# A change to a kernel

A Trainium2 kernel in raw Bass. Each change is traced through the code before it is run; then its result is given, and at the end why.

## The inputs

From the reference program:

~~~python
kernel_name = 'mk_seq_preln_d1_jaxref_r4_b1bb38'
~~~

The reference program's inputs, by name, type and shape:

~~~text
L0_attn_q_x: float32 [4, 2048, 256]
L0_attn_ln1_w: float32 [256]
L0_attn_ln1_b: float32 [256]
L0_attn_wq: float32 [256, 256]
L0_attn_bq: float32 [256]
L0_attn_wk: float32 [256, 256]
L0_attn_bk: float32 [256]
L0_attn_wv: float32 [256, 256]
L0_attn_bv: float32 [256]
L0_attn_wo: float32 [256, 256]
L0_attn_bo: float32 [256]
L0_attn_ln2_w: float32 [256]
L0_attn_ln2_b: float32 [256]
L0_attn_fc_w: float32 [256, 1024]
L0_attn_fc_b: float32 [1024]
L0_attn_proj_w: float32 [1024, 256]
L0_attn_proj_b: float32 [256]
L0_ffn_gate_w: float32 [8, 256]
L0_ffn_gate_b: float32 [8]
L0_ffn_expert_w: float32 [8, 256, 256]
L0_ffn_expert_b: float32 [8, 256]
~~~

## The kernel

This version passes the check below. Parts that the changes do not touch are left out, as marked.

~~~python
import numpy as np
from contextlib import ExitStack
import concourse.bass as bass
from concourse import mybir
BATCH, SEQ, D = 4, 2048, 256
H, HD = 16, 16
MLP = 4 * D
E = 8
TOP = 2
P = 128
NC = D // P
NM = MLP // P
T = 512
SUB = T // P
TILES = BATCH * SEQ // T
PER_BATCH = SEQ // T
RING = 4
XRING = 4
X2RING = 2
SLOTS = 4
NQ = 4
QT = T // NQ
TB = 4
TA = 2 * TB
GG = QT // TA
RG = 4
ROUNDS = GG // RG
K_PARTS, Q_PARTS = (0, 0, 1), (0, 1, 0)
KP = HD * len(K_PARTS)
TERMS = tuple(zip(K_PARTS, Q_PARTS))
EPS = 1e-5
DEN_EPS = 1e-6
LAG = {"L": 0, "DS": 0, "D1": 0, "X": 0, "D2": 0, "QK": 1, "VL": 1, "VT": 1, "B0": 1, "B9": 1, "Y": 2, "N": 2, "A2": 2, "R": 2,
       "H": 2, "J7": 3, "JA": 3, "XS": 4, "J2": 4, "Z": 4, "E": 4, "F1": 7, "F3": 7, "FX": 7, "XL": 7, "F2": 7}
FULL = ["L", "XS", "M1", "J2", "Y", "M2", "DS", "M3", "Z", "D1", "M4", "VL", "XL", "QK", "X", "E", "J7", "F1", "N", "D2", "A2", "F3",
        "FX", "R", "VT", "F2", "B0", "H", "B9", "JA"]
HEAD = ["L", "XS", "M1", "J2", "Y", "M2", "DS", "M3", "Z", "D1", "M4", "VL", "XL", "QK", "E", "X", "J7", "G", "N", "D2", "F1", "A2",
        "F3", "FX", "R", "VT", "F2", "B0", "H", "B9", "JA"]
def of_round(r):
    return "BC" if r[0] == "M" else r[0], int(r[1]) - 1
def rounds(name):
    out = {}
    for r in range(ROUNDS):
        c, b = {
            "pq_full0": (1, 0), "pq_free0": (1, 0), "pq_full1": (1, 0), "pq_free1": (1, 0), "rest_ready": (2, 0),
            "pt_free0": (0, r % 2 == 0), "pt_free1": (0, r % 2 == 1), "am_used": (0, 1),
            "ps_full0": (0, 2 * (r < ROUNDS - 1)), "ps_free0": (0, 2 * (r < ROUNDS - 1)),
            "ps_full1": (0, 2 * (r < ROUNDS - 1)), "ps_free1": (0, 2 * (r < ROUNDS - 1)),
            "nd_out": (0, 16 * (r == ROUNDS - 1)), "num_in": (0, 48 * (r == ROUNDS - 1)),
        }[name]
        out.update({f"B{r + 1}": int(b), f"C{r + 1}": c, f"M{r + 1}": int(b) + c})
    return out
INC = {
    "pt_full0": {"P": 1, "X": 1, "D2": 1, "VT": 1, "H": 1, "F2": 1, "G": 1},
    "pt_free0": {"P": 1, "X": 1, "D2": 1, "VT": 1, "H": 1, "F2": 1, "G": 1, **rounds("pt_free0")},
    "pt_full1": {"X": 1, "D2": 1, "VT": 1, "H": 1, "F2": 1},
    "pt_free1": {"X": 1, "D2": 1, "VT": 1, "H": 1, "F2": 1, **rounds("pt_free1")},
    "pq_full0": {"D2": 1, "F1": 1, "F3": 1, **rounds("pq_full0")},
    "pq_free0": {"D2": 1, "F1": 1, "F3": 1, **rounds("pq_free0")},
    "pq_full1": {"D2": 1, "F1": 1, "F3": 1, **rounds("pq_full1")},
    "pq_free1": {"D2": 1, "F1": 1, "F3": 1, **rounds("pq_free1")},
    "am_used": rounds("am_used"),
    "ps_full0": {"B0": 1, "B9": 1, "D2": 1, "A2": 1, "E": 1, "VT": 1, **rounds("ps_full0")},
    "ps_free0": {"B0": 1, "B9": 1, "D2": 1, "A2": 1, "E": 1, "VT": 1, **rounds("ps_free0")},
    "ps_full1": {"B0": 1, "B9": 1, "D2": 1, "A2": 1, "E": 1, "VT": 1, **rounds("ps_full1")},
    "ps_free1": {"B0": 1, "B9": 1, "D2": 1, "A2": 1, "E": 1, "VT": 1, **rounds("ps_free1")},
    "pj_full0": {"J7": 1}, "pj_free0": {"JA": 1}, "pj_full1": {"J7": 1}, "pj_free1": {"JA": 1},
    "x_in": {"L": 16},
    "x2_out": {"XS": 16}, "x2_in": {"XL": 16},
    "var_ready": {"DS": 1, "A2": 1}, "rstd_ready": {"DS": 1, "A2": 1},
    "varz_ready": {"J2": 1}, "rstdz_ready": {"J2": 1},
    "xhat_ready": {"D1": 1},
    "f_ready": {"D2": 2 * NC}, "hi_ready": {"D2": 2 * NC}, "lo_ready": {"D2": 2 * NC},
    "q_out": {"D2": 64}, "k_out": {"D2": 64}, "v_out": {"D2": 16},
    "q_in": {"QK": 64}, "k_in": {"QK": 64}, "v_in": {"VL": 16 * NQ},
    "nd_out": rounds("nd_out"), "num_in": rounds("num_in"),
    "attnT_ready": {"N": 1},
# ... lines 78 to 89 left out
class Place:
    def __init__(self, stage, i, base, rates):
        self.stage, self.i, self.base, self.rates = stage, i, base, rates
        self.t = i - LAG[stage] if stage in LAG else None
    def at(self, name, more=0):
        value = self.base.get(name, 0) + more
        for index, rate in self.rates:
            if rate.get(name, 0):
                value = index * rate[name] + value
        return value
def total(stages):
    out = {}
    for name, by in INC.items():
        out[name] = sum(by.get(s, 0) for s in stages)
    return out
def plus(a, b, times=1):
    return {k: a.get(k, 0) + times * b.get(k, 0) for k in INC}
def walk(eng, run):
    base = total(["P"])
    def stages(names, i, rates):
        nonlocal base
        for s in names:
            run(Place(s, i, base, rates))
            base = plus(base, total([s]))
    def loop(lo, hi, names):
        nonlocal base
        rate = total(names)
        at = base
        with eng.Fori(0, hi - lo) as k:
            stages(names, k + lo, [(k, rate)])
        base = plus(at, rate, hi - lo)
    first = ["L", "DS", "D1", "X", "D2"]
    second = ["QK", "VL", "VT", "B0", "B9"]
    late = ["XS", "J2", "Z", "E"]
    last = ["XL", "F1", "F3", "FX", "F2"]
    def without(names, *out):
        return [s for s in names if s not in out]
    stages(["L", "DS", "D1", "X", "D2"], 0, [])
    stages(["L", "DS", "D1", "VL", "QK", "X", "D2", "WS", "VT", "B0", "B9"], 1, [])
    stages([s.replace("M", "B") for s in without(FULL, "J7", "JA", *late, *last)], 2, [])
    stages(without(FULL, *late, *last), 3, [])
    loop(4, 7, without(FULL, *last))
    at, rate, head = base, total(FULL), total(HEAD)
    epoch = plus(head, rate, PER_BATCH - 1)
    with eng.Fori(0, 2) as e:
        stages(HEAD, e * PER_BATCH + 7, [(e, epoch)])
        with eng.Fori(0, PER_BATCH - 1) as k:
            stages(FULL, e * PER_BATCH + k + 8, [(e, epoch), (k, rate)])
# ... lines 138 to 144 left out
def build(nc, x, wqkv, wo, fcw, pjw, gw, ew, eb, cols, rows, ident_d, mask_d, out):
    f32 = mybir.dt.float32
    f32r = mybir.dt.float32r
    ALU = mybir.AluOpType
    ACT = mybir.ActivationFunctionType
    AX = mybir.AxisListType.X
    ctx = ExitStack()
    with ctx:
        def sb(name, shape, dt=f32):
            return ctx.enter_context(nc.sbuf_tensor(name, shape, dt))
        def sem(name):
            return ctx.enter_context(nc.semaphore(name))
        w_qkv = sb("w_qkv", [P, 3, NC, D])
# ... lines 158 to 163 left out
        NCOL = 4 * NC + 3 * NC + NM
        col = sb("col", [P, NCOL])
        ln1w, ln1b, ln2w, ln2b = (col[:, NC * n:NC * (n + 1)] for n in range(4))
        b_qkv = col[:, 8:8 + 3 * NC]
        b_fc = col[:, 8 + 3 * NC:8 + 3 * NC + NM]
        row = sb("row", [P, 2 * D + 2 * E])
        ident = sb("ident", [P, P])
        mask = sb("mask", [P, P])
        mhalf = sb("mhalf", [P, 2 * SUB])
        x_sb = sb("x_sb", [P, XRING, SUB, D])
# ... lines 174 to 176 left out
        w_fc32 = zT[:, 2:4].rearrange("p r c t -> p (r c t)").rearrange("p (c m) -> p c m", c=NC)
# ... lines 178 to 204 left out
        vb = sb("vb", [P, NQ * GG, 2 * HD])
# ... lines 206 to 209 left out
        vd = ot
# ... lines 211 to 223 left out
        choice_i = ctx.enter_context(nc.sbuf_tensor("choice_i", [P, 4], mybir.dt.int32))
        pt = [ctx.enter_context(nc.psum_tensor(f"pt{n}", [P, 512], f32)) for n in range(2)]
        pq = [ctx.enter_context(nc.psum_tensor(f"pq{n}", [P, 512], f32)) for n in range(2)]
        ps = [ctx.enter_context(nc.psum_tensor(f"ps{n}", [P, 512], f32)) for n in range(2)]
        pj = [ctx.enter_context(nc.psum_tensor(f"pj{n}", [P, 512], f32)) for n in range(2)]
        qk_dram = [nc.dram_tensor(f"scratch_{n}", (len(TERMS), 2, 2, D, QT), f32, kind="Internal").ap() for n in "qk"]
        x2_dram = nc.dram_tensor("scratch_x2", (TILES, P, SUB, D), f32, kind="Internal").ap()
        v_dram = nc.dram_tensor("scratch_v", (D, T), f32, kind="Internal").ap()
        nd_dram = nc.dram_tensor("scratch_nd", (NQ, 2 * HD, H, QT), f32, kind="Internal").ap()
        S = {name: sem(name) for name in INC}
        w_in = [sem(f"w_in{n}") for n in range(9)]
        fold_done = sem("fold_done")
        const_done = sem("const_done")
        split_done = sem("split_done")
        x_t = x.rearrange("(n s p) d -> n p s d", s=SUB, p=P)
        out_t = out.rearrange("(n s p) d -> n p s d", s=SUB, p=P)
        block = ctx.enter_context(nc.Block())
        held = sem("held")
        def waiter(eng, own=False):
            def wait(name, value):
                if not isinstance(value, int) or value > 0:
                    eng.wait_ge(S[name], value)
                    if own and not isinstance(value, int):
                        eng.sem_inc(held, 1)
            return wait
        def qk_bank(j):
            return (ps[j], f"ps_full{j}") if j < NC else (pt[j - NC], f"pt_full{j - NC}")
        def vt_bank(u):
            return (pt[u], f"pt_full{u}") if u < 2 else (ps[u - 2], f"ps_full{u - 2}")
        def more_chosen(eng):
            return eng.value_load(choice_i[0:1, TOP:TOP + 1], min_val=0, max_val=1)
        @block.sync
        def _(sp):
            wait = waiter(sp, own=True)
            for n, (dst, src) in enumerate([
                (ident[:, :], ident_d), (col[:, :], cols), (w_qkv[:, :, :, :], wqkv), (row[:, :], rows),
                (mask[:, :], mask_d), (w_fc32, fcw), (w_o32, wo), (w_pj32, pjw),
                (w_g[:, :, :], gw),
            ]):
                sp.dma_start(dst, src).then_inc(w_in[n], 16)
            def run(p):
                at = p.at
                if p.stage == "L":
                    for u in range(2):
                        wait(f"pj_free{u}", at(f"pj_free{u}"))
                    sp.dma_start(x_sb[:, p.t % XRING], x_t[p.t]).then_inc(S["x_in"], 16)
                if p.stage == "XS":
                    for u in range(2):
                        wait(f"pj_free{u}", at(f"pj_free{u}"))
                    sp.dma_start(x2_dram[p.t], x2_sb[:, p.t % X2RING]).then_inc(S["x2_out"], 16)
                if p.stage == "XL":
                    wait("x2_out", at("x2_out"))
                    wait("out_stored", at("out_stored"))
                    sp.dma_start(out_sb[:, :, :], x2_dram[p.t]).then_inc(S["x2_in"], 16)
                if p.stage == "D2":
                    for n, c in enumerate("qk"):
                        wait(f"{c}_in", at(f"{c}_in"))
                        for m in range(NC):
# ... lines 282 to 284 left out
                            for (lo, hi), src in ((both, part), (again, part[:, 0:NQ])):
                                dst = qk_dram[n][lo:hi].rearrange("w f q (c p) t -> c p (w f q) t", p=P)[m]
                                sp.dma_start(dst, src).then_inc(S[f"{c}_out"], 16)
                if p.stage == "VL":
                    wait("v_out", at("v_out"))
                    wait("nd_out", at("nd_out"))
                    if isinstance(p.t, int) and p.t == 0:
                        sp.wait_ge(const_done, 4)
                    for j in range(NQ):
                        src = v_dram.rearrange("(h d) (j t) -> j d h t", d=HD, j=NQ)
                        sp.dma_start(vd[32 * j:32 * j + HD], src[j]).then_inc(S["v_in"], 16)
                if p.stage == "QK":
                    for b in range(2):
                        wait(f"ps_full{b}", at(f"ps_full{b}"))
                    for n, c, dst in ((0, "q", qd), (1, "k", kd)):
                        wait(f"{c}_out", at(f"{c}_out"))
                        for f in range(2):
                            for q in range(2):
                                sp.dma_start(dst[64 * f:64 * f + KP, q].bitcast(f32),
                                             qk_dram[n][:, f, q].rearrange("w (d h) t -> w d (h t)", h=H)
                                             ).then_inc(S[f"{c}_in"], 16)
                if p.stage in ("B4", "M4"):
                    wait("pt_free0", at("pt_free0"))
                    wait("pt_free1", at("pt_free1", 1))
                    sp.dma_start(nd_dram.rearrange("j e h t -> (j e) (h t)"), ot[:, :, :].rearrange("p h t -> p (h t)")
                                 ).then_inc(S["nd_out"], 16)
                    wait("attnT_ready", at("attnT_ready"))
                    wait("nd_out", at("nd_out", 16))
                    for c, dst in ((0, num[:, 0]), (1, num[:, 1]), (2, den)):
                        src = nd_dram[:, P // H * c:P // H * (c + 1)].rearrange("j e h t -> (e h) j t")
                        sp.dma_start(dst.rearrange("p (j t) -> p j t", j=NQ), src).then_inc(S["num_in"], 16)
                if p.stage == "FX":
                    wait("choice_ready", at("choice_ready"))
                    more = more_chosen(sp)
                    with sp.If(more > 0):
                        with sp.Fori(0, E) as e:
                            sp.wait_ge(S["x_sum"], at("x_sum", 2 * e))
                            sp.sem_inc(held, 1)
                            sp.dma_start(w_x, ew[:, e]).then_inc(S["xw_in"], 16)
                            sp.dma_start(b_e[:, TOP], eb[:, e]).then_inc(S["xw_in"], 16)
                    with sp.Else():
                        sp.sem_inc(S["xw_in"], 32 * E)
                if p.stage == "F2":
                    for u in range(2):
                        wait(f"pt_free{u}", at(f"pt_free{u}", 1))
                    sp.dma_start(out_t[p.t], out_sb[:, :, :]).then_inc(S["out_stored"], 16)
            walk(sp, run)
            sp.wait_ge(S["out_stored"], 16 * (TILES + 1))
        @block.gpsimd
        def _(pool):
            wait = waiter(pool)
            nc.gpsimd.memset(mhalf[:, :], -0.5).then_inc(const_done, 1)
            nc.gpsimd.memset(vd[:, :, :], 0.0).then_inc(const_done, 1)
            nc.gpsimd.memset(vb[:, :, :], 1.0).then_inc(const_done, 1)
            nc.gpsimd.memset(held_act[:, :], 0.0).then_inc(const_done, 1)
            nc.gpsimd.memset(zero[:, :], 0.0).then_inc(const_done, 1)
            for j in range(NQ):
                nc.gpsimd.memset(den_eps[32 * j:32 * (j + 1)], DEN_EPS).then_inc(const_done, 1)
                pool.wait_ge(const_done, 6 + 2 * j)
                nc.gpsimd.memset(den_eps[32 * j:32 * j + HD], 0.0).then_inc(const_done, 1)
            pool.wait_ge(const_done, 5 + 2 * NQ)
            pool.wait_ge(w_in[3], 16)
            pool.sem_inc(S["s_ready"], 1)
            pool.sem_inc(S["acc_ready"], 1)
            pool.sem_inc(S["out_stored"], 16)
            for name in ("x_mm", "x_ge", "x_sum"):
                pool.sem_inc(S[name], 1)
            pool.sem_inc(S["xw_in"], 16)
            pool.sem_inc(S["chosen_in"], 16)
            def rows_of(lo):
                return row[:, lo:lo + D].unsqueeze(1).broadcast_to([P, SUB, D])
            def run(p):
                at = p.at
                if p.stage == "DS":
                    wait("var_ready", at("var_ready", 1))
                    nc.gpsimd.tensor_tensor(rs1[:, p.t % RING], var2[:, :, :],
                                            mhalf[:, :].rearrange("p (a s) -> p a s", a=2), ALU.pow).then_inc(S["rstd_ready"], 1)
                if p.stage == "Y":
                    wait("y_ready", at("y_ready", 1))
                    nc.gpsimd.tensor_tensor(x1[:, :, :], x1[:, :, :], rows_of(0), ALU.add).then_inc(S["yb_ready"], 1)
                    slot = x_sb[:, p.t % XRING]
                    nc.gpsimd.tensor_tensor(slot, slot, rows_of(D), ALU.add).then_inc(S["pool_chain"], 1)
                if p.stage == "A2":
                    slot = x_sb[:, p.t % XRING]
                    wait("var_ready", at("var_ready", 1))
                    nc.gpsimd.tensor_tensor(rs[:, :], var2[:, 0], mhalf[:, 0:SUB], ALU.pow).then_inc(S["rstd_ready"], 1)
                    for b in range(2):
                        wait(f"ps_free{b}", at(f"ps_free{b}", 1))
                    wait("pool_chain", at("pool_chain"))
                    pool.sem_inc(held, 1)
                    nc.gpsimd.tensor_tensor(slot, slot, x1[:, :, :], ALU.add).then_inc(S["s_ready"], 1)
                if p.stage == "J2":
                    wait("varz_ready", at("varz_ready", 1))
                    nc.gpsimd.tensor_tensor(rsz[:, :], varz[:, :], mhalf[:, 0:SUB], ALU.pow).then_inc(S["rstdz_ready"], 1)
            walk(pool, run)
        @block.scalar
        def _(act):
            wait = waiter(act)
            act.wait_ge(fold_done, 1)
            act.wait_ge(const_done, 5 + 2 * NQ)
            def run(p):
                at = p.at
                if p.stage == "X":
                    wait("rest_ready", at("rest_ready"))
                    wait("acc_ready", at("acc_ready"))
                    for c in range(NC):
                        wait(f"pt_full{c}", at(f"pt_full{c}", 1))
                        nc.scalar.activation(xhT[:, c], pt[c][:, :], ACT.Identity).then_inc(S[f"pt_free{c}"], 1)
                if p.stage == "D2":
                    nc.scalar.activation(held_act[:, 1:2], held_act[:, 0:1], ACT.Exp)
                    wait("acc_ready", at("acc_ready"))
                    wait("v_out", at("v_out"))
                    for m in range(NC):
                        wait(f"pq_full{m}", at(f"pq_full{m}", 1))
                        nc.scalar.activation(feat_v[:, m], pq[m][:, :], ACT.Identity,
                                             bias=b_qkv[:, 2 * NC + m:2 * NC + m + 1]).then_inc(S[f"pq_free{m}"], 1)
                    wait("v_in", at("v_in"))
                    for m in range(NC):
                        wait(f"pq_free{m}", at(f"pq_free{m}", 1))
                    act.dma_start(v_dram.rearrange("(c p) t -> p c t", p=P), feat_v[:, :, :]).then_inc(S["v_out"], 16)
                    wait("am_used", at("am_used"))
                    def rounded(j):
                        wait("f_ready", at("f_ready", j + 1))
                        src = (fq, fk)[j // NC][:, j % NC]
                        nc.scalar.activation(hidden[:, j, 0], src, ACT.Identity).then_inc(S["hi_ready"], 1)
                    for j in range(2 * NC):
                        bank, full = qk_bank(j)
                        wait(full, at(full, 1))
                        wait("f_ready", at("f_ready", max(j - 1, 0)))
                        nc.scalar.activation(expb[:, j % 2], bank[:, :], ACT.Exp, bias=b_qkv[:, j:j + 1])
                        nc.scalar.activation(relub[:, j % 2], bank[:, :], ACT.Relu,
                                             bias=b_qkv[:, j:j + 1]).then_inc(S[full.replace("full", "free")], 1)
                        if j:
                            rounded(j - 1)
                    rounded(2 * NC - 1)
                if p.stage == "VT":
                    for u in range(4):
                        bank, full = vt_bank(u)
                        wait(full, at(full, 1))
                        src = bank[:, :].rearrange("p (g j e) -> p j g e", g=4, j=NQ)[:, :, :, 0:HD]
                        dst = vb[:, :, :].rearrange("p (j g) e -> p j g e", j=NQ)[:, :, 4 * u:4 * u + 4, 0:HD]
                        nc.scalar.activation(dst, src, ACT.Identity).then_inc(S[full.replace("full", "free")], 1)
                if p.stage == "H":
                    for c in range(NC):
                        wait(f"pt_full{c}", at(f"pt_full{c}", 1))
                        nc.scalar.activation(hT[:, 0, c], pt[c][:, :], ACT.Identity).then_inc(S["h_round"], 1)
                if p.stage[0] in "BCM" and p.stage not in ("B0", "B9"):
                    parts, r = of_round(p.stage)
                    for u in range(2):
                        if "C" in parts:
                            m = 2 * r + u
                            wait(f"pq_full{u}", at(f"pq_full{u}", 1))
                            if m == 0:
                                wait("acc_ready", at("acc_ready"))
                                wait("q_out", at("q_out"))
                                wait("k_out", at("k_out"))
                            wait("rest_ready", at("rest_ready", u - 1 if r else 0))
                            nc.scalar.activation(gelub[:, u], pq[u][:, :], ACT.Gelu, bias=b_fc[:, m:m + 1])
                            nc.scalar.activation(hidden[:, m % SLOTS, 0], pq[u][:, :], ACT.Gelu,
                                                 bias=b_fc[:, m:m + 1]).then_inc(S[f"pq_free{u}"], 1)
                        if "B" in parts and u == 0:
                            wait("am_used", at("am_used", 1))
                            dst = ot[:, :, :].rearrange("p h (a g) -> p g (h a)", g=GG)
                            src = pt[r % 2][:, :].rearrange("p (g a) -> p g a", g=RG)
                            nc.scalar.activation(dst[:, RG * r:RG * (r + 1)], src, ACT.Identity,
                                                 bias=den_eps[:, :]).then_inc(S[f"pt_free{r % 2}"], 1)
                if p.stage == "E":
                    for c in range(NC):
                        wait(f"ps_full{c}", at(f"ps_full{c}", 1))
                        nc.scalar.activation(zT[:, p.t % RING, c], ps[c][:, :], ACT.Identity,
                                             accum_out=pooled[:, c, bass.ds(p.t % RING, 1)]).then_inc(S[f"ps_free{c}"], 1)
# ... lines 456 to 485 left out
                                act.wait_ge(S["x_mm"], at("x_mm", 2 * e + m + 1))
                                nc.scalar.activation(ge[:, m], pq[m][:, :], ACT.Gelu,
                                                     bias=b_e[:, TOP, m:m + 1]).then_inc(S["x_ge"], 1)
                    with act.Else():
                        act.sem_inc(S["x_ge"], 2 * E)
            walk(act, run)
        @block.vector
        def _(dve):
            wait = waiter(dve)
            dve.wait_ge(w_in[1], 16)
            dve.wait_ge(S["pt_full0"], 1)
            nc.vector.tensor_tensor(col[:, 8:8 + 3 * NC + NM], col[:, 8:8 + 3 * NC + NM],
                                    pt[0][:, 0:3 * NC + NM], ALU.add).then_inc(S["pt_free0"], 1)
            for n in range(3):
                for c in range(NC):
                    nc.vector.tensor_scalar(w_qkv[:, n, c], w_qkv[:, n, c], ln1w[:, c:c + 1], None, ALU.mult)
            for c in range(NC):
                last = nc.vector.tensor_scalar(w_fc32[:, c], w_fc32[:, c], ln2w[:, c:c + 1], None, ALU.mult)
            last.then_inc(fold_done, 1)
            dve.wait_ge(w_in[3], 16)
            dve.wait_ge(w_in[4], 16)
            dve.wait_ge(const_done, 4)
            def run(p):
                at = p.at
                links = [0]
                def link(ins):
                    links[0] += 1
                    ins.then_inc(S["dve_chain"], 1)
                    wait("dve_chain", at("dve_chain", links[0]))
                def transposed():
                    wait("pt_full0", at("pt_full0"))
                    wait("pt_full1", at("pt_full1"))
                def hold():
                    nc.vector.memset(held_at[:, :], 0.0)
                def stats(src, into):
                    hold()
                    for s in range(SUB):
                        last = nc.vector.bn_stats(stat[:, s], src[:, s])
                    link(last)
                    hold()
                    for s in range(SUB):
                        last = nc.vector.bn_aggr(into[:, s], stat[:, s])
                    link(last)
                def normed(dst, src, mean, rstd):
                    for s in range(SUB):
                        last = nc.vector.tensor_scalar(dst[:, s], src[:, s], mean(s), rstd(s), ALU.subtract, ALU.mult)
                    return last
                if p.stage in ("DS", "D1", "Y"):
                    slot = p.t % XRING
                    m1 = mv1[:, p.t % RING]
                    r1 = rs1[:, p.t % RING]
                if p.stage == "DS":
                    wait("x_in", at("x_in"))
                    stats(x_sb[:, slot], mv)
                    nc.vector.tensor_copy(m1, mv[:, :, :])
                    nc.vector.tensor_scalar(var2[:, 0], mv[:, :, 1], 1.0 + EPS, EPS * EPS, ALU.mult, ALU.add)
                    nc.vector.tensor_scalar(var2[:, 1], mv[:, :, 1], EPS, None, ALU.add).then_inc(S["var_ready"], 1)
                if p.stage == "D1":
                    wait("rstd_ready", at("rstd_ready"))
                    transposed()
                    wait("lo_ready", at("lo_ready"))
                    normed(xhat, x_sb[:, slot], lambda s: m1[:, s, 0:1], lambda s: r1[:, 0, s:s + 1]).then_inc(S["xhat_ready"], 1)
                if p.stage == "WS":
                    dve.wait_ge(fold_done, 1)
                    dve.wait_ge(w_in[6], 16)
                    dve.wait_ge(w_in[7], 16)
                    for n, (w, w32) in enumerate(((w_o, w_o32), (w_fc, w_fc32), (w_pj, w_pj32))):
                        nc.vector.tensor_copy(w[:, 0], w32).then_inc(split_done, 1)
                        dve.wait_ge(split_done, 2 * n + 1)
                        nc.vector.tensor_tensor(w[:, 1], w32, w[:, 0].bitcast(f32), ALU.subtract).then_inc(split_done, 1)
                if p.stage == "D2":
                    def rest(j):
                        wait("hi_ready", at("hi_ready", j + 1))
                        src = (fq, fk)[j // NC][:, j % NC]
                        nc.vector.tensor_tensor(hidden[:, j, 1], src, hidden[:, j, 0].bitcast(f32),
                                                ALU.subtract).then_inc(S["lo_ready"], 1)
                    for j in range(2 * NC):
                        _, full = qk_bank(j)
                        free = full.replace("full", "free")
                        wait(free, at(free, 1))
                        nc.vector.scalar_tensor_tensor((fq, fk)[j // NC][:, j % NC], expb[:, j % 2], 1.0, relub[:, j % 2],
                                                       ALU.min, ALU.add).then_inc(S["f_ready"], 1)
                        if j:
                            rest(j - 1)
                    rest(2 * NC - 1)
                def masked(h, k):
                    for b in range(2):
                        wait(f"ps_full{b}", at(f"ps_full{b}", k))
                        nc.vector.tensor_tensor(am[:, 2 * b + h].rearrange("p (g n) -> p g n", n=P),
                                                ps[b][:, :].rearrange("p (g n) -> p g n", n=P),
                                                mask[:, :].unsqueeze(1).broadcast_to([P, RG, P]),
                                                ALU.mult).then_inc(S[f"ps_free{b}"], 1)
                if p.stage == "B0":
                    wait("f_ready", at("f_ready"))
# ... lines 580 to 592 left out
                if p.stage == "H":
                    for c in range(NC):
                        wait("h_round", at("h_round", c + 1))
                        nc.vector.tensor_tensor(hT[:, 1, c], pt[c][:, :], hT[:, 0, c].bitcast(f32),
                                                ALU.subtract).then_inc(S[f"pt_free{c}"], 1)
                if p.stage == "N":
                    wait("num_in", at("num_in"))
# ... lines 600 to 603 left out
                if p.stage == "Y":
                    wait("s_ready", at("s_ready"))
                    wait("h_ready", at("h_ready"))
                    normed(x1, x_sb[:, slot], lambda s: m1[:, s, 0:1], lambda s: r1[:, 1, s:s + 1]).then_inc(S["y_ready"], 1)
                if p.stage == "A2":
                    wait("yb_ready", at("yb_ready"))
# ... lines 610 to 641 left out
                if p.stage == "G":
# ... lines 643 to 649 left out
                    link(nc.vector.scalar_tensor_tensor(g8[:, LOGIT], pt[0][:, 0:E], 1.0 / SEQ, row[:, 2 * D:2 * D + E],
                                                        ALU.mult, ALU.add))
                    nc.vector.memset(held_at[:, :], 0.0).then_inc(S["pt_free0"], 1)
                    link(nc.vector.max(g8[:, TOP8], g8[:, LOGIT]))
                    nc.vector.tensor_scalar(g8[:, SHIFTED], g8[:, LOGIT], g8[:, TOP8, 0:1], None,
# ... lines 655 to 677 left out
                if p.stage == "F1":
                    wait("gate_ready", at("gate_ready"))
                    for m in range(NC):
                        wait(f"pq_free{m}", at(f"pq_free{m}", 1))
                        nc.vector.tensor_scalar(acc[:, m], ge[:, m], gtop[:, 0:1], None, ALU.mult).then_inc(S["acc_ready"], 1)
                if p.stage == "F3":
                    for m in range(NC):
                        wait(f"pq_free{m}", at(f"pq_free{m}", 1))
                        wait("acc_ready", at("acc_ready", m))
                        nc.vector.scalar_tensor_tensor(acc[:, m], ge3[:, m], gtop[:, 1:2], acc[:, m],
                                                       ALU.mult, ALU.add).then_inc(S["acc_ready"], 1)
                if p.stage == "FX":
                    more = more_chosen(dve)
                    with dve.If(more > 0):
                        with dve.Fori(0, E) as e:
                            for m in range(NC):
                                dve.wait_ge(S["x_ge"], at("x_ge", 2 * e + m + 1))
                                nc.vector.scalar_tensor_tensor(acc[:, m], ge[:, m], g8[:, REST, bass.ds(e, 1)], acc[:, m],
                                                               ALU.mult, ALU.add).then_inc(S["x_sum"], 1)
                    with dve.Else():
                        dve.sem_inc(S["x_sum"], 2 * E)
                if p.stage == "F2":
                    wait("x2_in", at("x2_in"))
                    for u in range(2):
                        wait(f"pt_full{u}", at(f"pt_full{u}", 1))
                        o = out_sb[:, 2 * u:2 * u + 2]
                        nc.vector.tensor_tensor(o, pt[u][:, :].rearrange("p (s d) -> p s d", d=D), o,
                                                ALU.add).then_inc(S[f"pt_free{u}"], 1)
            walk(dve, run)
        @block.tensor
        def _(pe):
            wait = waiter(pe)
            for n in (0, 1, 2, 5):
                pe.wait_ge(w_in[n], 16)
            for n in range(3 * NC + NM):
                for c in range(NC):
                    if n < 3 * NC:
                        w, b = w_qkv[:, n // NC, c, P * (n % NC):P * (n % NC + 1)], ln1b[:, c:c + 1]
                    else:
                        w, b = w_fc32[:, c, P * (n - 3 * NC):P * (n - 3 * NC + 1)], ln2b[:, c:c + 1]
                    last = nc.tensor.matmul(pt[0][:, n:n + 1], w, b, start=(c == 0), stop=(c == NC - 1))
            last.then_inc(S["pt_full0"], 1)
            pe.wait_ge(fold_done, 1)
            for n in range(6, 9):
                pe.wait_ge(w_in[n], 16)
            def run(p):
                at = p.at
                def bank_q(n, k):
                    wait(f"pq_free{n}", at(f"pq_free{n}", k))
                def transposed(bank, src, c):
                    for s in range(SUB):
                        last = nc.tensor.transpose(bank[:, P * s:P * (s + 1)], src[:, s, P * c:P * (c + 1)], ident[:, :])
                    return last
                def transposes(src):
                    for c in range(NC):
                        wait(f"pt_free{c}", at(f"pt_free{c}"))
                        transposed(pt[c], src, c).then_inc(S[f"pt_full{c}"], 1)
                def expert(w, m):
                    for c in range(NC):
                        last = nc.tensor.matmul(pq[m][:, :], w[:, c, P * m:P * (m + 1)], zT[:, p.t % RING, c],
                                                start=(c == 0), stop=(c == NC - 1))
                    return last
                def copied(k):
                    for c in range(2):
                        wait(f"pt_free{c}", at(f"pt_free{c}", k))
                if p.stage == "X":
                    wait("xhat_ready", at("xhat_ready"))
                    transposes(xhat)
                if p.stage == "D2":
                    copied(0)
                    for j in (4, 5, 0, 1, 2, 3):
                        bank, full = (pq[j % 2], f"pq_full{j % 2}") if j >= 2 * NC else qk_bank(j)
                        free = full.replace("full", "free")
                        wait(free, at(free))
                        for c in range(NC):
                            last = nc.tensor.matmul(bank[:, :], w_qkv[:, j // NC, c, P * (j % NC):P * (j % NC + 1)],
                                                    xhT[:, c], start=(c == 0), stop=(c == NC - 1))
                        last.then_inc(S[full], 1)
                if p.stage == "VT":
                    wait("v_in", at("v_in"))
                    for u in range(4):
                        bank, full = vt_bank(u)
                        free = full.replace("full", "free")
                        wait(free, at(free))
                        for g in range(4):
                            last = nc.tensor.transpose(bank[:, P * g:P * (g + 1)],
                                                       vd[:, :, :].rearrange("p h t -> p (h t)")[:, 4 * u + g::GG], ident[:, :])
                        last.then_inc(S[full], 1)
                def scores(r, h):
                    def group(src, j, g):
                        return src[64 * (j // 2):64 * (j // 2) + KP, j % 2, RG * r + g::GG]
                    for g in range(RG):
                        for j in (h, h + 2):
                            last = nc.tensor.matmul(ps[j // 2][:, P * g:P * (g + 1)], group(kd, j, g), group(qd, j, g),
                                                    start=True, stop=True)
                            if g == RG - 1:
                                last.then_inc(S[f"ps_full{j // 2}"], 1)
                def weighted(r):
                    for g in range(RG):
                        for j in range(NQ):
                            last = nc.tensor.matmul(pt[r % 2][32 * j:32 * j + 32, P * g:P * (g + 1)], vb[:, GG * j + RG * r + g],
                                                    am[:, j, P * g:P * (g + 1)], start=True, stop=True)
                    last.then_inc(S["am_used"], 1)
# ... lines 781 to 794 left out
                def up(m):
                    bank_q(m % 2, 0)
                    if m == 0:
                        wait("h_round", at("h_round"))
                        copied(0)
                    order = [(a, b, c) for a, cb in ((0, (0, 1)), (1, (0,))) for c in range(NC) for b in cb]
                    for n, (a, b, c) in enumerate(order):
                        last = nc.tensor.matmul(pq[m % 2][:, :], w_fc[:, b, c, P * m:P * (m + 1)], hT[:, a, c],
                                                start=(n == 0), stop=(n == len(order) - 1))
                    last.then_inc(S[f"pq_full{m % 2}"], 1)
# ... lines 805 to 811 left out
                elif p.stage[0] in "BCM":
                    parts, r = of_round(p.stage)
                    for u in range(2):
                        if "C" in parts:
                            up(2 * r + u)
                        if "B" in parts and u == 0:
                            for c in (0, 1) if r == 0 else (r % 2,):
                                wait(f"pt_free{c}", at(f"pt_free{c}"))
                            for b in range(2):
                                wait(f"ps_free{b}", at(f"ps_free{b}"))
# ... lines 822 to 890 left out
def kernel(**inputs):
# ... lines 892 to 894 left out
    def chunks(w):
        return np.moveaxis(w.reshape(-1, P, *w.shape[1:]), 1, 0)
    def heads_inner(w):
        return np.swapaxes(w.reshape(*w.shape[:-1], H, HD), -1, -2).reshape(w.shape)
    arrays = {
# ... lines 900 to 909 left out
        "rows": np.tile(np.concatenate([get["attn_bo"], get["attn_proj_b"], get["ffn_gate_b"],
# ... lines 911 to 916 left out
    for name, a in arrays.items():
        a = np.ascontiguousarray(a)
        maps[f"in_{name}"] = a
        args.append(nc.dram_tensor(f"in_{name}", a.shape, mybir.dt.from_np(a.dtype), kind="ExternalInput").ap())
    out = nc.dram_tensor("out", (BATCH * SEQ, D), mybir.dt.float32, kind="ExternalOutput").ap()
# ... lines 922 to 925 left out
~~~

## The check

Each version is built for the chip and then run in the instruction-level simulator with its race detector on. The run must end, and the outputs must be finite and agree with the reference within bounds. A version can fail by a data race, a semaphore race, a deadlock, NaN or inf, wrong values, a read of memory that it has not written, or a refusal by the build. The simulator fills memory that was never written with NaN and refuses most reads of bytes that still belong to an earlier tile.

## Change 1, to the kernel above

~~~diff
--- before.py
+++ after.py
@@ -51,8 +51,8 @@
         out.update({f"B{r + 1}": int(b), f"C{r + 1}": c, f"M{r + 1}": int(b) + c})
     return out
 INC = {
-    "pt_full0": {"P": 1, "X": 1, "D2": 1, "VT": 1, "H": 1, "F2": 1, "G": 1},
-    "pt_free0": {"P": 1, "X": 1, "D2": 1, "VT": 1, "H": 1, "F2": 1, "G": 1, **rounds("pt_free0")},
+    "pt_full0": {"W1": 1, "WS": 1, "X": 1, "D2": 1, "VT": 1, "H": 1, "F2": 1, "G": 1},
+    "pt_free0": {"W1": 1, "WS": 1, "X": 1, "D2": 1, "VT": 1, "H": 1, "F2": 1, "G": 1, **rounds("pt_free0")},
     "pt_full1": {"X": 1, "D2": 1, "VT": 1, "H": 1, "F2": 1},
     "pt_free1": {"X": 1, "D2": 1, "VT": 1, "H": 1, "F2": 1, **rounds("pt_free1")},
     "pq_full0": {"D2": 1, "F1": 1, "F3": 1, **rounds("pq_full0")},
@@ -60,10 +60,10 @@
     "pq_full1": {"D2": 1, "F1": 1, "F3": 1, **rounds("pq_full1")},
     "pq_free1": {"D2": 1, "F1": 1, "F3": 1, **rounds("pq_free1")},
     "am_used": rounds("am_used"),
-    "ps_full0": {"B0": 1, "B9": 1, "D2": 1, "A2": 1, "E": 1, "VT": 1, **rounds("ps_full0")},
-    "ps_free0": {"B0": 1, "B9": 1, "D2": 1, "A2": 1, "E": 1, "VT": 1, **rounds("ps_free0")},
-    "ps_full1": {"B0": 1, "B9": 1, "D2": 1, "A2": 1, "E": 1, "VT": 1, **rounds("ps_full1")},
-    "ps_free1": {"B0": 1, "B9": 1, "D2": 1, "A2": 1, "E": 1, "VT": 1, **rounds("ps_free1")},
+    "ps_full0": {"B0": 1, "B9": 1, "D2": 1, "A2": 1, "E": 1, **rounds("ps_full0")},
+    "ps_free0": {"B0": 1, "B9": 1, "D2": 1, "A2": 1, "E": 1, **rounds("ps_free0")},
+    "ps_full1": {"B0": 1, "B9": 1, "D2": 1, "A2": 1, "E": 1, **rounds("ps_full1")},
+    "ps_free1": {"B0": 1, "B9": 1, "D2": 1, "A2": 1, "E": 1, **rounds("ps_free1")},
     "pj_full0": {"J7": 1}, "pj_free0": {"JA": 1}, "pj_full1": {"J7": 1}, "pj_free1": {"JA": 1},
     "x_in": {"L": 16},
     "x2_out": {"XS": 16}, "x2_in": {"XL": 16},
@@ -124,8 +124,10 @@
     last = ["XL", "F1", "F3", "FX", "F2"]
     def without(names, *out):
         return [s for s in names if s not in out]
-    stages(["L", "DS", "D1", "X", "D2"], 0, [])
-    stages(["L", "DS", "D1", "VL", "QK", "X", "D2", "WS", "VT", "B0", "B9"], 1, [])
+    stages(["DS"], 0, [])
+    stages(["L"], 1, [])
+    stages(["D1", "W1", "X", "D2"], 0, [])
+    stages(["DS", "D1", "VL", "QK", "X", "D2", "WS", "VT", "B0", "B9"], 1, [])
     stages([s.replace("M", "B") for s in without(FULL, "J7", "JA", *late, *last)], 2, [])
     stages(without(FULL, *late, *last), 3, [])
     loop(4, 7, without(FULL, *last))
@@ -234,6 +236,7 @@
         w_in = [sem(f"w_in{n}") for n in range(9)]
         fold_done = sem("fold_done")
         const_done = sem("const_done")
+        x0_in = sem("x0_in")
         split_done = sem("split_done")
         x_t = x.rearrange("(n s p) d -> n p s d", s=SUB, p=P)
         out_t = out.rearrange("(n s p) d -> n p s d", s=SUB, p=P)
@@ -248,13 +251,12 @@
             return wait
         def qk_bank(j):
             return (ps[j], f"ps_full{j}") if j < NC else (pt[j - NC], f"pt_full{j - NC}")
-        def vt_bank(u):
-            return (pt[u], f"pt_full{u}") if u < 2 else (ps[u - 2], f"ps_full{u - 2}")
         def more_chosen(eng):
             return eng.value_load(choice_i[0:1, TOP:TOP + 1], min_val=0, max_val=1)
         @block.sync
         def _(sp):
             wait = waiter(sp, own=True)
+            sp.dma_start(x_sb[:, 0], x_t[0]).then_inc(x0_in, 16)
             for n, (dst, src) in enumerate([
                 (ident[:, :], ident_d), (col[:, :], cols), (w_qkv[:, :, :, :], wqkv), (row[:, :], rows),
                 (mask[:, :], mask_d), (w_fc32, fcw), (w_o32, wo), (w_pj32, pjw),
@@ -292,7 +294,7 @@
                         sp.wait_ge(const_done, 4)
                     for j in range(NQ):
                         src = v_dram.rearrange("(h d) (j t) -> j d h t", d=HD, j=NQ)
-                        sp.dma_start(vd[32 * j:32 * j + HD], src[j]).then_inc(S["v_in"], 16)
+                        sp.dma_start(vd[j:NQ * HD:NQ], src[j]).then_inc(S["v_in"], 16)
                 if p.stage == "QK":
                     for b in range(2):
                         wait(f"ps_full{b}", at(f"ps_full{b}"))
@@ -301,7 +303,7 @@
                         for f in range(2):
                             for q in range(2):
                                 sp.dma_start(dst[64 * f:64 * f + KP, q].bitcast(f32),
-                                             qk_dram[n][:, f, q].rearrange("w (d h) t -> w d (h t)", h=H)
+                                             qk_dram[n][:, f, q].rearrange("w (d h) t -> d w (h t)", h=H)
                                              ).then_inc(S[f"{c}_in"], 16)
                 if p.stage in ("B4", "M4"):
                     wait("pt_free0", at("pt_free0"))
@@ -418,12 +420,11 @@
                             rounded(j - 1)
                     rounded(2 * NC - 1)
                 if p.stage == "VT":
-                    for u in range(4):
-                        bank, full = vt_bank(u)
-                        wait(full, at(full, 1))
-                        src = bank[:, :].rearrange("p (g j e) -> p j g e", g=4, j=NQ)[:, :, :, 0:HD]
-                        dst = vb[:, :, :].rearrange("p (j g) e -> p j g e", j=NQ)[:, :, 4 * u:4 * u + 4, 0:HD]
-                        nc.scalar.activation(dst, src, ACT.Identity).then_inc(S[full.replace("full", "free")], 1)
+                    for u in range(2):
+                        wait(f"pt_full{u}", at(f"pt_full{u}", 1))
+                        src = pt[u][:, :].rearrange("p (g d j) -> p j g d", d=HD, j=NQ)
+                        dst = vb[:, :, :].rearrange("p (j g) e -> p j g e", j=NQ)[:, :, GG // 2 * u:GG // 2 * (u + 1), 0:HD]
+                        nc.scalar.activation(dst, src, ACT.Identity).then_inc(S[f"pt_free{u}"], 1)
                 if p.stage == "H":
                     for c in range(NC):
                         wait(f"pt_full{c}", at(f"pt_full{c}", 1))
@@ -492,19 +493,6 @@
         @block.vector
         def _(dve):
             wait = waiter(dve)
-            dve.wait_ge(w_in[1], 16)
-            dve.wait_ge(S["pt_full0"], 1)
-            nc.vector.tensor_tensor(col[:, 8:8 + 3 * NC + NM], col[:, 8:8 + 3 * NC + NM],
-                                    pt[0][:, 0:3 * NC + NM], ALU.add).then_inc(S["pt_free0"], 1)
-            for n in range(3):
-                for c in range(NC):
-                    nc.vector.tensor_scalar(w_qkv[:, n, c], w_qkv[:, n, c], ln1w[:, c:c + 1], None, ALU.mult)
-            for c in range(NC):
-                last = nc.vector.tensor_scalar(w_fc32[:, c], w_fc32[:, c], ln2w[:, c:c + 1], None, ALU.mult)
-            last.then_inc(fold_done, 1)
-            dve.wait_ge(w_in[3], 16)
-            dve.wait_ge(w_in[4], 16)
-            dve.wait_ge(const_done, 4)
             def run(p):
                 at = p.at
                 links = [0]
@@ -535,6 +523,8 @@
                     m1 = mv1[:, p.t % RING]
                     r1 = rs1[:, p.t % RING]
                 if p.stage == "DS":
+                    if isinstance(p.t, int) and p.t == 0:
+                        dve.wait_ge(x0_in, 16)
                     wait("x_in", at("x_in"))
                     stats(x_sb[:, slot], mv)
                     nc.vector.tensor_copy(m1, mv[:, :, :])
@@ -545,8 +535,24 @@
                     transposed()
                     wait("lo_ready", at("lo_ready"))
                     normed(xhat, x_sb[:, slot], lambda s: m1[:, s, 0:1], lambda s: r1[:, 0, s:s + 1]).then_inc(S["xhat_ready"], 1)
+                if p.stage == "W1":
+                    dve.wait_ge(w_in[1], 16)
+                    dve.wait_ge(const_done, 4)
+                    wait("pt_full0", at("pt_full0", 1))
+                    nc.vector.tensor_tensor(b_qkv, b_qkv, pt[0][:, 0:3 * NC], ALU.add).then_inc(S["pt_free0"], 1)
+                    for n in range(3):
+                        for c in range(NC):
+                            last = nc.vector.tensor_scalar(w_qkv[:, n, c], w_qkv[:, n, c], ln1w[:, c:c + 1], None, ALU.mult)
+                    last.then_inc(fold_done, 1)
                 if p.stage == "WS":
-                    dve.wait_ge(fold_done, 1)
+                    wait("pt_full0", at("pt_full0", 1))
+                    nc.vector.tensor_tensor(b_fc, b_fc, pt[0][:, 0:NM], ALU.add).then_inc(S["pt_free0"], 1)
+                    for c in range(NC):
+                        last = nc.vector.tensor_scalar(w_fc32[:, c], w_fc32[:, c], ln2w[:, c:c + 1], None, ALU.mult)
+                    last.then_inc(fold_done, 1)
+                    dve.wait_ge(fold_done, 2)
+                    dve.wait_ge(w_in[3], 16)
+                    dve.wait_ge(w_in[4], 16)
                     dve.wait_ge(w_in[6], 16)
                     dve.wait_ge(w_in[7], 16)
                     for n, (w, w32) in enumerate(((w_o, w_o32), (w_fc, w_fc32), (w_pj, w_pj32))):
@@ -707,18 +713,7 @@
         @block.tensor
         def _(pe):
             wait = waiter(pe)
-            for n in (0, 1, 2, 5):
-                pe.wait_ge(w_in[n], 16)
-            for n in range(3 * NC + NM):
-                for c in range(NC):
-                    if n < 3 * NC:
-                        w, b = w_qkv[:, n // NC, c, P * (n % NC):P * (n % NC + 1)], ln1b[:, c:c + 1]
-                    else:
-                        w, b = w_fc32[:, c, P * (n - 3 * NC):P * (n - 3 * NC + 1)], ln2b[:, c:c + 1]
-                    last = nc.tensor.matmul(pt[0][:, n:n + 1], w, b, start=(c == 0), stop=(c == NC - 1))
-            last.then_inc(S["pt_full0"], 1)
-            pe.wait_ge(fold_done, 1)
-            for n in range(6, 9):
+            for n in range(3):
                 pe.wait_ge(w_in[n], 16)
             def run(p):
                 at = p.at
@@ -740,6 +735,22 @@
                 def copied(k):
                     for c in range(2):
                         wait(f"pt_free{c}", at(f"pt_free{c}", k))
+                if p.stage == "W1":
+                    for n in range(3 * NC):
+                        for c in range(NC):
+                            last = nc.tensor.matmul(pt[0][:, n:n + 1], w_qkv[:, n // NC, c, P * (n % NC):P * (n % NC + 1)],
+                                                    ln1b[:, c:c + 1], start=(c == 0), stop=(c == NC - 1))
+                    last.then_inc(S["pt_full0"], 1)
+                    pe.wait_ge(fold_done, 1)
+                if p.stage == "WS":
+                    for n in range(5, 9):
+                        pe.wait_ge(w_in[n], 16)
+                    wait("pt_free0", at("pt_free0"))
+                    for n in range(NM):
+                        for c in range(NC):
+                            last = nc.tensor.matmul(pt[0][:, n:n + 1], w_fc32[:, c, P * n:P * (n + 1)], ln2b[:, c:c + 1],
+                                                    start=(c == 0), stop=(c == NC - 1))
+                    last.then_inc(S["pt_full0"], 1)
                 if p.stage == "X":
                     wait("xhat_ready", at("xhat_ready"))
                     transposes(xhat)
@@ -755,14 +766,13 @@
                         last.then_inc(S[full], 1)
                 if p.stage == "VT":
                     wait("v_in", at("v_in"))
-                    for u in range(4):
-                        bank, full = vt_bank(u)
-                        free = full.replace("full", "free")
-                        wait(free, at(free))
-                        for g in range(4):
-                            last = nc.tensor.transpose(bank[:, P * g:P * (g + 1)],
-                                                       vd[:, :, :].rearrange("p h t -> p (h t)")[:, 4 * u + g::GG], ident[:, :])
-                        last.then_inc(S[full], 1)
+                    rows, n = vd[0:NQ * HD].rearrange("p h t -> p (h t)"), NQ * HD
+                    for u in range(2):
+                        wait(f"pt_free{u}", at(f"pt_free{u}"))
+                        pe.sem_inc(held, 1)
+                        for g in range(GG // 2):
+                            last = nc.tensor.transpose(pt[u][:, n * g:n * (g + 1)], rows[:, GG // 2 * u + g::GG], ident[0:n, 0:n])
+                        last.then_inc(S[f"pt_full{u}"], 1)
                 def scores(r, h):
                     def group(src, j, g):
                         return src[64 * (j // 2):64 * (j // 2) + KP, j % 2, RG * r + g::GG]
~~~

### Trace

1. The diff, hunk by hunk.
 - `INC`: `pt_full0`/`pt_free0` lose "P" and gain "W1" and "WS"; the four `ps_*` rows lose "VT".
 - `walk`: the prologue becomes DS(0), L(1), then D1, W1, X, D2 of 0, then DS and the rest of 1.
 - New semaphore `x0_in`; `vt_bank` is removed; SP loads `x_sb[:, 0]` first.
 - VL destination becomes partitions `vd[j:NQ*HD:NQ]`; QK source becomes `d w (h t)`.
 - ACT VT: two banks `pt[0]`, `pt[1]`, new rearrangement.
 - DVE: the preamble is removed; DS gains an `x0_in` wait; W1 is new; WS gains the fc fold.
 - PE: the preamble is cut to `w_in[0..2]`; W1 and WS are new; VT uses two banks of eight 64-row transposes.

2. Is tile 0 awaited properly without `x_in`? DS(0) has base `x_in` 0, so `wait` skips it, and `dve.wait_ge(x0_in, 16)` holds instead, as `p.t` is the int 0. L(1) raises the base to 16. DS(1) waits 16, and DS(2), after L(2), waits 32. Tile 0 is read next by D1 on the same engine, later by pool through `y_ready`. Every read has its wait.

3. Could two L loads share `x_in` in flight, so that 16 is met by a mixture? The Trainium skill's DMA page warns of exactly that. L(2) comes after SP's D2(1). Part of that stage is left out, but QK(2) and later stages are not needed for the count: D2(1)'s output DMAs send features that derive from DS(1), so SP must be held behind DS(1), which has waited 16. In the printed lines L(1) and L(0) use different semaphores. No mixture is seen.

4. Does the removal of the DVE preamble lose a needed wait? It held `w_in[1]`, `pt_full0`, `w_in[3]`, `w_in[4]` and `const_done` 4. DS(0) reads `x_sb` and writes `stat`, `mv`, `m1`, `var2`; D1(0) waits `rstd_ready`, which pool posts only after `const_done` 13. So `xhat` is written after every memset. W1 restores `w_in[1]` and `const_done` 4. The mask and rows are waited for in WS, before B0 masks and before G. Allocation lines that could alias are left out, but the visible ones show no overlap.

5. W1 in numbers. PE has waited `w_in[0..2]`, writes `pt[0]` columns 0 to 5, and posts `pt_full0` = 1. DVE waits `at("pt_full0", 1)` = 0 + 1, adds to `b_qkv`, posts `pt_free0` = 1, then scales six `w_qkv` blocks; the last posts `fold_done` = 1. PE waits for 1 before D2. X waits `pt_free0` ≥ 1 before it overwrites `pt[0]`. ACT waits `fold_done` 1 at its start, after the bias add on the in-order DVE queue. Reads of the unscaled weights finish before the scaling.

6. Can the prologue deadlock, with ACT and PE both held on `fold_done`? DVE reaches W1 after DS(0) and D1(0). D1(0) needs pool's `rstd_ready`; its `pt_full` and `lo_ready` bases are 0. Pool needs `w_in[3]` and its own memsets. PE runs W1 before X. No link returns to ACT, so the chain advances.

7. WS. After D2(1) the `pt_free0` base is W1 1 + 2 × (X + D2) = 5. PE waits 5, having waited `w_in[5..8]`, writes columns 0 to 7 and posts `pt_full0` = 6. DVE waits 6, updates `b_fc`, posts `pt_free0` = 6, scales `w_fc32`, posts `fold_done` = 2 and waits 2 before the splits. VT on PE waits `pt_free0` 6; ACT waits `pt_full0` 7. Is 6 posted by one party only? ACT's fourth increment, the one to 5, is required by PE before WS, so the order of ACT and DVE increments is fixed. The earlier waiters on `fold_done` 1 (ACT and PE) precede this stage. `b_fc` is first used in a C round of i = 3, behind PE and H chains that follow WS. `w_fc32` lies in `zT[:, 2:4]`, and E, its next writer, first runs in the loop from 4.

8. Do the `ps` banks lose an ordering when VT leaves them? VT's full and free posts go together with its `INC` entries. At i = 1 the bank goes from D2 (ACT frees) to the B0 scores; in FULL from D2 to A2 to B0. Each full and free pair stays balanced, and the printed round code waits `ps_free` at its base. SP's QK wait on `ps_full` follows the new base. It closes on the counts.

9. VL and VT layout. Destination j takes partitions j, j+4, …, j+60, so row = 4d + j: 16 rows of 16 × 128 values. The four together fill rows 0 to 63, all that VT reads; `v_in` remains 64. Is a partition step of 4 legal? The skill's one-row rule on dim 0 is for compute engines; for DMA it says the partition comes from dim 0, and here dim 0 carries the step. The first VL waits `const_done` 4, past the `vd` memset.

10. Transposes: `rows[:, 8u+g::16]` is [64, 128] and `ident[0:64, 0:64]` gives [128, 64]. Eight of 64 columns fill 512 fp32, one bank. Column = 64g + 4d + j. ACT views it as (g d j) → p j g d, shape [128, 4, 8, 16]; the destination is `vb` viewed as j, g with g from 8u to 8u+7 and e = d. For u = 0 that is g 0–7, for u = 1 g 8–15. The output partition m has t = 16(m mod 8) + g and head m // 8, matching the `GG` stride in scores. The ones at columns 16–31 of `vb` are left alone. The new locals `rows` and `n` in PE's `run` shadow nothing that printed code there needs.

11. Is `vd`/`ot` overwritten before VT's transposes finish? ACT's copies wait `pt_full1`, posted by the last transpose, and ACT writes `ot` only later in the B rounds. The next VL waits `nd_out`. `held` increments on PE have no waiter.

12. QK order. Partition becomes 3d + w instead of 16w + d. Both q and k use the same line, and `scores` contracts all 48 rows of both, so products pair the same (w, d). Source [16, 3, 2048] and destination [48, 2048] have equal counts, and (h t) merges, since h steps `QT`. The sum changes only in order.

13. Weighing: no fault found. The riskiest new access is PE's WS write into `pt[0]` between D2 and VT, closed by `wait("pt_free0", at("pt_free0"))` with "WS" in both `INC` rows; second is the strided partition DMA. Left-out lines leave a remainder of doubt. The forecast is a pass.

Verdict before the run: it passes the check (chance of passing: 86 in 100).

### Result

The version passed the check. It also gave the right result on a Trainium2 chip.

## Why change 1 passed

A near version failed with a semaphore race:

~~~text
SemaphoreRace: SP (I-62) increments semaphore 117:x_in from 16 to 32 and is not ordered after DVE (I-3099)'s wait for it >= 16, which can be met by SP (I-52) (incremented it to 16) and also by this update: on hardware the wait may pass after either.
~~~

From that version to this one:

~~~diff
--- before.py
+++ after.py
@@ -66,5 +66,5 @@
     "ps_free1": {"B0": 1, "B9": 1, "D2": 1, "A2": 1, "E": 1, **rounds("ps_free1")},
     "pj_full0": {"J7": 1}, "pj_free0": {"JA": 1}, "pj_full1": {"J7": 1}, "pj_free1": {"JA": 1},
-    "x_in": {"P": 16, "L": 16},
+    "x_in": {"L": 16},
     "x2_out": {"XS": 16}, "x2_in": {"XL": 16},
     "var_ready": {"DS": 1, "A2": 1}, "rstd_ready": {"DS": 1, "A2": 1},
@@ -237,4 +237,5 @@
         fold_done = sem("fold_done")
         const_done = sem("const_done")
+        x0_in = sem("x0_in")
         split_done = sem("split_done")
         x_t = x.rearrange("(n s p) d -> n p s d", s=SUB, p=P)
@@ -256,5 +257,5 @@
         def _(sp):
             wait = waiter(sp, own=True)
-            sp.dma_start(x_sb[:, 0], x_t[0]).then_inc(S["x_in"], 16)
+            sp.dma_start(x_sb[:, 0], x_t[0]).then_inc(x0_in, 16)
             for n, (dst, src) in enumerate([
                 (ident[:, :], ident_d), (col[:, :], cols), (w_qkv[:, :, :, :], wqkv), (row[:, :], rows),
@@ -523,4 +524,6 @@
                     r1 = rs1[:, p.t % RING]
                 if p.stage == "DS":
+                    if isinstance(p.t, int) and p.t == 0:
+                        dve.wait_ge(x0_in, 16)
                     wait("x_in", at("x_in"))
                     stats(x_sb[:, slot], mv)
@@ -767,4 +770,5 @@
                     for u in range(2):
                         wait(f"pt_free{u}", at(f"pt_free{u}"))
+                        pe.sem_inc(held, 1)
                         for g in range(GG // 2):
                             last = nc.tensor.transpose(pt[u][:, n * g:n * (g + 1)], rows[:, GG // 2 * u + g::GG], ident[0:n, 0:n])
~~~

The tight place is the early load of tile 0. SP now starts `sp.dma_start(x_sb[:, 0], x_t[0]).then_inc(x0_in, 16)` ahead of the weights, and `stages(["L"], 1, [])` sends tile 1 before any printed line makes SP wait for DVE's read of tile 0. Two loads may thus be in flight together.

In the near version both raised `x_in`: the first from 0 to 16, the second from 16 to 32. DS(0) waited for 16, and the message says that wait could be met by either update. On the chip a DMA reaches its 16 in single steps from up to 16 engines, so a mixture of the two loads could fill the count while part of tile 0 is missing; the DMA page of the Trainium skill describes this.

Here tile 0 has `x0_in` to itself, and DS(0) holds on `dve.wait_ge(x0_in, 16)`. With "P" gone from the `x_in` row, DS(0)'s `x_in` value is 0 and the helper skips it; DS(1) waits for 16, which only L(1) can supply by then if L(2) is held behind DS(1).

The same pair of versions also differs by `pe.sem_inc(held, 1)` in VT. The printed message does not concern it, and what it prevents is not shown.

The trace in hindsight. Steps 2 and 3 decided it: a separate semaphore for tile 0, and L(2) issued after work that needs DS(1). Step 3 names the very hazard of the near version's message.

Step 6 is false in "D1(0) needs pool's `rstd_ready`; its `pt_full` and `lo_ready` bases are 0" only if a base were raised earlier; DS and L raise neither, so it stands. Recounted and right: `pt_free0` 5 before WS, 6 after it, eight 64-column transposes filling 512 columns, rows 4d + j. 

Step 3 rests partly on D2 lines left out on SP, steps 4 and 8 on unprinted allocations and round code. The pass settles their ordering doubts for the simulator; the chip run gave a right result, which does not prove every order. Step 11 dismisses `held` without explaining the increment.

To carry over. When a prologue load is moved ahead so that two DMAs can be in flight before the first wait, check that the wait for the first cannot be met by the second's increments; a semaphore of its own for the early load closes it.
